# A change to a kernel

A Trainium2 kernel in raw Bass. Each change is traced through the code before it is run; then its result is given, and at the end why.

## The inputs

From the reference program:

~~~python
kernel_name = 'mk_adj_resnorm_d4_adj_512_6e130a'
~~~

The reference program's inputs, by name, type and shape:

~~~text
x: float32 [128, 64, 512]
adj: int32 [64, 64]
L0_gnn_W: float32 [512, 1024]
L0_gnn_b: float32 [512]
L1_gnn_W_heads: float32 [4, 512, 512]
L1_gnn_a_heads: float32 [4, 1024]
L1_gnn_W_out: float32 [2048, 512]
L1_gnn_a_out: float32 [1024]
L1_gnn_w1: float32 [512, 512]
L1_gnn_b1: float32 [512]
L1_gnn_w2: float32 [512, 512]
L1_gnn_b2: float32 [512]
L1_gnn_ln_gamma: float32 [512]
L1_gnn_ln_beta: float32 [512]
L2_gnn_W: float32 [512, 512]
L2_gnn_a_src: float32 [512]
L2_gnn_a_dst: float32 [512]
L3_gnn_W: float32 [512, 512]
L3_gnn_a_src: float32 [512]
L3_gnn_a_dst: float32 [512]
~~~

## The kernel

This version passes the check below. Parts that the changes do not touch are left out, as marked.

~~~python
from contextlib import ExitStack
import concourse.bass as bass
from concourse import mybir
F32 = mybir.dt.float32
F32R = mybir.dt.float32r
I32 = mybir.dt.int32
ALU = mybir.AluOpType
ACT = mybir.ActivationFunctionType
AX_X = mybir.AxisListType.X
P = 128
D = 512
KC = D // P
NODES = 64
# ... lines 14 to 19 left out
def ge(eng, sem, value):
    if not isinstance(value, int) or value > 0:
        eng.wait_ge(sem, value)
def capped(n, most):
    return min(n, most) if isinstance(n, int) else n
def split_passes(hi_lhs, lo_lhs, hi_rhs, lo_rhs):
    return ((hi_lhs, hi_rhs), (hi_lhs, lo_rhs), (lo_lhs, hi_rhs))
def product(nc, out, lhs, rhs, chunks, first=True, last=True):
    n = len(chunks)
    for c, (kl, kr) in enumerate(chunks):
        passes = split_passes(lhs[0][:, kl, :], lhs[1][:, kl, :], rhs[0][:, kr, :], rhs[1][:, kr, :])
        for q, (a, b) in enumerate(passes):
            ins = nc.tensor.matmul(out, a, b, start=first and c == 0 and q == 0,
                                   stop=last and c == n - 1 and q == 2)
    return ins
class Attention:
    def __init__(self, nc, mem, ctx, name, heads, slope, scores_psum, turned_psum, mask=None, f_parts=1):
        def sb(n, shape, dt=F32):
            return mem.enter_context(nc.sbuf_tensor(f"{name}_{n}", shape, dt))
        def sem(n):
            return ctx.enter_context(nc.semaphore(f"{name}_{n}"))
# ... lines 41 to 43 left out
        self.turned_psum = turned_psum
# ... lines 45 to 53 left out
        self.turned = sb("turned", [P, heads, P])
        self.pause = sb("pause", [P, 1])
        self.zeroed = sem("zeroed")
        self.f_ready, self.diag_ready, self.scores_done = sem("f_ready"), sem("diag_ready"), sem("scores_done")
        self.summed, self.leaky, self.masked = sem("summed"), sem("leaky"), sem("masked")
        self.peaked, self.exp_ready, self.inverted = sem("peaked"), sem("exp_ready"), sem("inverted")
        self.prob_ready, self.turned_done, self.turned_ready = (
            sem("prob_ready"), sem("turned_done"), sem("turned_ready"))
    def pool_zero(self, nc):
        nc.gpsimd.memset(self.turned[:], 0.0).then_inc(self.zeroed, 1)
# ... lines 64 to 103 left out
    def pool_prob(self, nc, pool, t):
# ... lines 105 to 107 left out
        for g in range(2):
            ins = nc.gpsimd.tensor_tensor(self.prob[:, :, g, :], self.ex[:],
                                          self.inv[:, :, None].to_broadcast([P, self.heads, NODES]), ALU.mult)
        ins.then_inc(self.prob_ready, 1)
    def pe_turn(self, nc, pe, t, ident):
        pe.wait_ge(self.prob_ready, t + 1)
        ge(pe, self.turned_ready, 2 * t)
        for h in range(self.heads):
            ins = nc.tensor.transpose(self.turned_psum[:, h, :],
# ... lines 117 to 125 left out
class HeadAttention:
# ... lines 127 to 129 left out
        def sem(n):
            return ctx.enter_context(nc.semaphore(f"{name}_{n}"))
# ... lines 132 to 139 left out
        self.turned = sb("turned", [P, 2, HEADS, NODES])
        self.pause = sb("pause", [P, 1])
        self.f_ready = [sem("f_ready0"), sem("f_ready1")]
        self.diag_ready, self.scores_done = sem("diag_ready"), sem("scores_done")
# ... lines 144 to 146 left out
        self.turned_done, self.turned_ready = sem("turned_done"), sem("turned_ready")
# ... lines 148 to 158 left out
    def dve_before_exp(self, nc, dve, t, p, j, fill):
# ... lines 160 to 175 left out
        nc.vector.tensor_tensor(self.e1, self.e2, self.peak[:, :, None].to_broadcast(self.shape),
                                ALU.subtract).then_inc(self.shifted, 1)
    def act_exp(self, nc, act, t):
# ... lines 179 to 181 left out
        nc.scalar.activation(self.ex, self.e1, ACT.Exp).then_inc(self.exp_ready, 1)
# ... lines 183 to 188 left out
    def pool_prob(self, nc, pool, t):
        pool.wait_ge(self.inverted, t + 1)
        ge(pool, self.turned_done, t)
        for g in range(2):
            ins = nc.gpsimd.tensor_tensor(self.prob[:, :, g, :], self.ex,
                                          self.inv[:, :, None].to_broadcast(self.shape), ALU.mult)
        ins.then_inc(self.prob_ready, 1)
    def pe_turn(self, nc, pe, t, ident):
        pe.wait_ge(self.prob_ready, t + 1)
        ge(pe, self.turned_ready, 2 * t)
        for h in range(HEADS):
            ins = nc.tensor.transpose(self.turned_psum[:, h, :],
                                      self.prob[:, h, :, :].rearrange("p g j -> p (g j)"), ident[:])
        ins.then_inc(self.turned_done, 1)
    def act_turned(self, nc, act, t, p, j, agg_done):
        act.wait_ge(self.turned_done, t + 1)
        ge(act, agg_done, 4 * (p - 1) + 2 + j + 1)
        for g in range(2):
            r = slice(g * NODES, (g + 1) * NODES)
            nc.scalar.copy(self.turned[r, j, :, :], self.turned_psum[r, :, r]).then_inc(self.turned_ready, 1)
# ... lines 209 to 212 left out
        def sem(n):
            return ctx.enter_context(nc.semaphore(f"{name}_{n}"))
# ... lines 215 to 248 left out
class SlotAttention:
    def __init__(self, nc, ctx, name, slot, cols, scores_psum, turned_psum):
        def sem(n):
            return ctx.enter_context(nc.semaphore(f"{name}_{n}"))
        def piece(at, width):
            return slot[:, at:at + width].rearrange("p (h n) -> p h n", h=1)
# ... lines 255 to 269 stand in the diff
        ge(act, self.inverted, t)
        nc.scalar.activation(self.ex[:, 0, :], self.e2[:, 0, :], ACT.Exp, bias=self.peak,
                             accum_out=self.total).then_inc(self.exp_ready, 1)
    def pe_turn(self, nc, pe, t, ident):
        pe.wait_ge(self.prob_ready, t + 1)
        ge(pe, self.turned_ready, 2 * t)
        nc.tensor.transpose(self.turned_psum[:, 0, :], self.prob[:, 0, :, :].rearrange("p g j -> p (g j)"),
# ... lines 277 to 287 stand in the diff
            return ctx.enter_context(nc.semaphore(f"{name}_{n}"))
        self.shifted = shifted
# ... lines 290 to 317 left out
def gnn_stack_kernel(nc, x, x_turned, adj, W0T, b0, Wh, ah, Wo, ao, w1, b1, w2, b2, gamma, beta,
                     W2, a2s, a2d, W3, a3s, a3d, out):
    B, N, _ = x.shape
    T = B * N // P
# ... lines 322 to 331 left out
    with ExitStack() as top:
        def sb(n, shape, dt=F32):
            return top.enter_context(nc.sbuf_tensor(n, shape, dt))
        def sem(n):
            return top.enter_context(nc.semaphore(n))
# ... lines 337 to 358 left out
        att_stored = sem("att_stored")
        stage_loaded = sem("stage_loaded")
        with ExitStack() as ctx:
            def sb(n, shape, dt=F32):
                return ctx.enter_context(nc.sbuf_tensor(n, shape, dt))
            def sem(n):
                return ctx.enter_context(nc.semaphore(n))
            XR, UN = 2, 4
            GROUP = 2 * KC
            WP = 2
# ... lines 369 to 387 left out
            wj_psum = ctx.enter_context(nc.psum_tensor("wj_psum", [P, D], F32))
            wi_psum = [ctx.enter_context(nc.psum_tensor(f"wi_psum{b}", [P, D], F32)) for b in range(2)]
            nb_psum = [ctx.enter_context(nc.psum_tensor(f"nb_psum{b}", [P, D], F32)) for b in range(2)]
            junk = ctx.enter_context(nc.psum_tensor("junk0", [P, D], F32))
            early_turn = ctx.enter_context(nc.psum_tensor("early_turn", [P, KC, P], F32))
# ... lines 393 to 439 left out
            def _(sp):
# ... lines 441 to 443 left out
                for k in range(2 * KC // WP):
                    piece = (k * WP + KC) % (2 * KC) * P
# ... lines 446 to 701 left out
            def _(pe):
                def products(t, r):
# ... lines 704 to 707 left out
                    for part in range(2):
# ... lines 709 to 711 left out
                        ins = product(nc, wj_psum[:], xT[b], w0, chunks, first=part == 0, last=part == 1)
                    ins.then_inc(wj_done, 1)
                    ge(pe, own_ready, t - 1)
                    for part in range(2):
# ... lines 716 to 718 left out
                        ins = product(nc, wi_psum[b][:], xT[b], w0, chunks, first=part == 0, last=part == 1)
# ... lines 720 to 733 left out
                def turn_early(i):
# ... lines 735 to 737 left out
                    for c in range(KC):
                        ins = nc.tensor.transpose(early_turn[:, c, :], early_x[:, c * P:(c + 1) * P], ident[:])
                    ins.then_inc(early_turned, 1)
                def dots_early(i):
                    pe.wait_ge(early_kept, i + 1)
                    for c in range(KC):
                        ins = nc.tensor.matmul(early_f.rearrange("p (k h) -> p k h", k=2), early_xT[:, c, :],
# ... lines 745 to 761 left out
        with ExitStack() as ctx:
# ... lines 763 to 765 left out
            def sem(n):
                return ctx.enter_context(nc.semaphore(n))
            def pb(n, shape):
                return ctx.enter_context(nc.psum_tensor(n, shape, F32))
            PAIRS = T // 2
# ... lines 771 to 777 left out
            who = [sb(f"who{j}", [P, D]) for j in range(2)]
            attT = sb("attT", [P, D])
# ... lines 780 to 785 left out
            agg = pb("agg", [P, 2, D])
            hp = [pb(f"hp{b}", [P, D]) for b in range(2)]
            wop = [pb(f"wop{j}", [P, D]) for j in range(2)]
            smallp = pb("smallp", [P, D])
            shared = pb("shared", [P, D])
# ... lines 791 to 800 left out
            agg_done, y_hi_ready, y_lo_ready = sem("agg_done"), sem("y_hi_ready"), sem("y_lo_ready")
# ... lines 802 to 804 left out
            wo_done, who_ready, fo_part, uo_done, exo_ready, nego_ready, att_ready = (
                sem("wo_done"), sem("who_ready"), sem("fo_part"), sem("uo_done"), sem("exo_ready"),
                sem("nego_ready"), sem("att_ready"))
# ... lines 808 to 810 left out
            R = 4
# ... lines 812 to 822 left out
            att = [late(f"att{b}", [P, D]) for b in range(2)]
            x1 = [late(f"x1r{b}", [P, D]) for b in range(2)]
            x1b, y, z1 = late("x1b", [P, D]), late("y", [P, D]), late("z1", [P, D])
            x2 = [late(f"x2_{r}", [P, D]) for r in range(R)]
            cols = late("cols", [P, D])
            x3 = [late(f"x3_{r}", [P, D]) for r in range(R)]
# ... lines 829 to 836 left out
            g2_rows, g2_terms, g2_z = late("g2_v_row", [P, 2, D]), late("g2_terms", [P, 2, D]), late("g2_z", [P, D])
            diag_v = [late(f"diag_v{k}", [P, KC, P]) for k in range(2)]
# ... lines 839 to 846 stand in the diff
                def __init__(self, name, q, agg, small, sums, own, at, rows, terms, aggS, z):
                    self.q, self.agg, self.sums = q, agg, sums
                    self.att = SlotAttention(nc, ctx, name, own, cols[:, at:at + 64], small[:, 0:NODES],
                                             small[:, NODES:NODES + P].rearrange("p (h n) -> p h n", h=1))
                    self.norm = SlotNorm(nc, ctx, name + "_n", cols[:, at + 64:at + 128], shifted=True)
                    self.v_row, self.terms, self.aggS, self.z = rows, terms, aggS, z
                    self.agg_done, self.agg_hi_ready, self.agg_lo_ready = (
# ... lines 854 to 856 left out
                    self.diag_v_ready, self.v_spread, self.v_ready, self.terms_ready = (
                        sem(name + "_diag_v_ready"), sem(name + "_v_spread"), sem(name + "_v_ready"),
# ... lines 859 to 865 stand in the diff
            att_loaded = [sem(f"att_loaded{b}") for b in range(2)]
            x1_loaded = [sem(f"x1_loaded{b}") for b in range(2)]
# ... lines 868 to 875 left out
            def run(eng, step, first=-2):
                for p in range(first, 2):
                    step(p)
                with eng.Fori(2, PAIRS - 2) as p:
# ... lines 880 to 885 stand in the diff
                return not isinstance(p, int) or 0 < p < PAIRS
            def later(p):
                return not isinstance(p, int) or p > 0
            def by_head(bank):
                return bank.rearrange("p (h c n) -> p h c n", h=2, c=KC)
            def run3(eng, step, ahead=1):
                stop = T // R - ahead
                for n in range(2, 2 * R):
                    step(n, n % R)
# ... lines 895 to 900 left out
            def live(n, lag):
                return not isinstance(n, int) or 0 <= n - lag < T
# ... lines 903 to 912 left out
            def _(sp):
                for j in range(2):
                    sp.dma_start(xa[j][:], rows(x1_rows, j)).then_inc(xa_loaded[j], 16)
                for b in range(2):
                    sp.wait_ge(x1_out[b], 16 * PAIRS)
# ... lines 918 to 928 left out
                def store_halves(s, j):
# ... lines 930 to 932 left out
                    sp.dma_start(rows(att_lo_rows, s), who[j][:]).then_inc(att_lo_stored, 16)
# ... lines 934 to 936 left out
                def store_natural(s):
                    sp.wait_ge(att_b2_made, s + 1)
                    sp.dma_start(rows(att_rows, s), attT[:]).then_inc(att_stored, 16)
# ... lines 940 to 1017 left out
            def _(pool):
# ... lines 1019 to 1095 left out
                def diag3(g, t):
                    pool.wait_ge(g.att.f_ready, 2 * t + 1)
                    ge(pool, g.att.scores_done, t)
                    nc.gpsimd.tensor_tensor(g.att.diag[:, 0, :], i64[:],
                                            g.att.f[:, 0:1].to_broadcast([P, NODES]), ALU.mult
                                            ).then_inc(g.att.diag_ready, 1)
# ... lines 1102 to 1105 left out
                def step3(n, r):
# ... lines 1107 to 1116 left out
                    if live(n, 3):
                        g2.norm.pool_rstd(nc, pool, n - 3, g2.x_ready, norm_consts)
                    if live(n, 1):
                        for k in range(2):
                            products3(g2, n - 1, k, x2[(r - 1) % R][:], x2_ready)
                        diag3(g2, n - 1)
                    if live(n, 3):
                        for k in range(2):
                            products3(g3, n - 3, k, x3[(r - 3) % R][:], g2.x_ready)
                    if isinstance(n, int) and n == 2:
# ... lines 1127 to 1136 stand in the diff
                pool.wait_ge(rows_loaded, 32)
                shift_x1(0, 0)
                ao_.pool_prob(nc, pool, 2 * m + 1)
                n_y.pool_rstd(nc, pool, 0, z1_ready, norm_consts)
                n_1.pool_rstd(nc, pool, 0, x2_ready, norm_consts)
                for k in range(2):
                    products3(g2, 0, k, x2[0][:], x2_ready)
                diag3(g2, 0)
                shift_x1(1, 1)
                split_att(2 * m, 0)
                pool.wait_ge(wo_done, 8 * PAIRS)
                run3(pool, step3)
            @block.scalar
            def _(act):
                def dots(t, p, j, ks):
                    for k in ks:
# ... lines 1153 to 1157 left out
                        nc.scalar.activation(terms[:, k % TR, :], terms[:, k % TR, :], ACT.Identity,
                                             accum_out=at.f[:, j, k:k + 1]).then_inc(at.f_ready[j], 1)
                def y_hi(p, q, j, side):
# ... lines 1161 to 1163 left out
                    own = slice(j * P, (j + 1) * P)
# ... lines 1165 to 1167 left out
                def exp(k, half):
                    act.wait_ge(h_done, 2 * k + half + 1)
                    ge(act, hT_lo_ready, 2 * (k - 1) + half + 1)
                    nc.scalar.activation(ex[half][:], hp[half][:], ACT.Exp).then_inc(ex_ready, 1)
                def h_hi(k, half):
                    act.wait_ge(hv_ready, 2 * k + half + 1)
                    ge(act, wo_done, 2 * (k - 1) + half + 1)
                    nc.scalar.copy(hT[0][:, 2 * half:2 * half + 2, :].rearrange("p c n -> p (c n)"), ex[half][:]
                                   ).then_inc(hT_hi_ready, 1)
                def keep_wo(m, j):
# ... lines 1178 to 1183 stand in the diff
                    nc.scalar.activation(attT[:], shared[:], ACT.Exp).then_inc(exo_ready, 1)
                def split_att(s, pairs_done):
                    act.wait_ge(att_ready, s + 1)
                    act.wait_ge(ao_.f_ready, 2 * pairs_done)
                    ge(act, att_hi_stored, 16 * s)
                    nc.scalar.copy(att_hi[:], attT[:]).then_inc(att_hi_made, 1)
                def keep_v(ks):
                    for k in ks:
                        act.wait_ge(v_spread, k + 1)
                        nc.scalar.copy(v_row[:, k, :], wop[k % 2][:]).then_inc(v_ready, 1)
# ... lines 1194 to 1322 left out
                keep_v([2])
                run(act, step, first=0)
# ... lines 1325 to 1331 stand in the diff
                def dot3(g, t, k):
                    ge(act, (g.att.diag_ready, g.att.summed)[k], t)
                    act.wait_ge(g.terms_ready, 2 * t + k + 1)
                    nc.scalar.activation(g.terms[:, k, :], g.terms[:, k, :], ACT.Identity,
                                         accum_out=g.att.f[:, k:k + 1]).then_inc(g.att.f_ready, 1)
# ... lines 1337 to 1340 left out
                def prob3(g, t):
                    act.wait_ge(g.att.gated, t + 1)
                    ge(act, g.att.turned_done, t)
                    nc.scalar.activation(g.att.prob[:, 0, :, :],
                                         g.att.ex[:, 0, None, :].to_broadcast([P, 2, NODES]),
                                         ACT.Identity, scale=g.att.inv[:]).then_inc(g.att.prob_ready, 1)
                def keep_att(n):
                    act.wait_ge(att_turned, n + 1)
                    ge(act, y_ready, n)
                    nc.scalar.copy(att_n[:], turn_h.rearrange("p c n -> p (c n)")).then_inc(att_kept, 1)
                def h1_relu(i, r, bank=hp[1]):
# ... lines 1352 to 1354 left out
                    for c in range(2):
                        own = slice(c * 2 * P, (c + 1) * 2 * P)
                        ins = nc.scalar.activation(h1[:, own], bank[:, own], ACT.Relu,
                                                   bias=b1_col[:, first + c:first + c + 1])
                    ins.then_inc(h1_ready, 1)
                def h1_hi(i, r):
                    _, own, b = halves(i, r)
                    act.wait_ge(h1_ready, i + 1)
                    ge(act, y_done, whole(i, r) - 2)
                    nc.scalar.copy(h1T[b][0][:, own, :].rearrange("p c n -> p (c n)"), h1[:]
                                   ).then_inc(h1T_hi_ready, 1)
                def weights_hi(k):
# ... lines 1367 to 1370 left out
                    for c in range(KC):
                        nc.scalar.copy(w_hi[:, k * KC + c, :], stage[k % 2][:, c, :]).then_inc(w_hi_parts, 1)
                def keep_rows(g):
                    for s in range(2):
                        act.wait_ge(g.v_spread, s + 1)
                        nc.scalar.copy(g.v_row[:, s, :], g.wide[s][:]).then_inc(g.v_ready, 1)
                def step3(n, r):
                    if live(n, 4):
# ... lines 1379 to 1384 stand in the diff
                        g2.att.act_exp(nc, act, n - 2)
                    if live(n, 4):
                        dot3(g3, n - 4, 1)
                    if live(n, 6):
                        ge(act, res_stored, 16 * (n - 6))
                        normalise3(g3.norm, n - 6, g3.z[:], res[:], g3.x_ready)
                    if live(n, 2):
                        prob3(g2, n - 2)
                    if live(n, -2):
                        h1_relu(n + 2, r + 2)
# ... lines 1395 to 1420 stand in the diff
                        weights_hi(3)
                m = PAIRS - 1
                h_hi(4 * m + 3, 1)
                act.wait_ge(h_done, 8 * PAIRS)
                weights_hi(0)
                out_exp(2 * m - 1)
# ... lines 1427 to 1430 left out
                h1_hi(0, 0)
# ... lines 1432 to 1435 left out
                h1_hi(1, 1)
                ao_.act_turned(nc, act, 2 * m)
                weights_hi(1)
# ... lines 1439 to 1445 stand in the diff
                act.wait_ge(terms_ready, NV * (T - EARLY))
                keep_rows(g2)
                ao_.act_turned(nc, act, 2 * m + 1)
                normalise3(n_1, 0, z1[:], x2[0][:], x2_ready)
                split_att(2 * m, PAIRS)
                keep_att(2)
                dot3(g2, 0, 0)
                weights_hi(2)
                dot3(g2, 0, 1)
                run3(act, step3)
            @block.vector
            def _(dve):
# ... lines 1458 to 1465 left out
                def y_lo(p, q, j, side):
                    dve.wait_ge(y_hi_ready, 2 * (4 * p + 2 * q + j) + side + 1)
                    own = slice(j * P, (j + 1) * P)
                    nc.vector.tensor_tensor(
# ... lines 1470 to 1472 left out
                        ALU.subtract).then_inc(y_lo_ready, 1)
# ... lines 1474 to 1480 left out
                def h_lo(k, half):
                    dve.wait_ge(hT_hi_ready, 2 * k + half + 1)
                    own = slice(2 * half, 2 * half + 2)
                    nc.vector.tensor_tensor(hT[1][:, own, :].rearrange("p c n -> p (c n)"), ex[half][:],
                                            hT[0][:, own, :].bitcast(F32).rearrange("p c n -> p (c n)"),
                                            ALU.subtract).then_inc(hT_lo_ready, 1)
                def out_f(s, j, junk=junk, fresh_junk=False):
# ... lines 1488 to 1494 left out
                    nc.vector.tensor_tensor_reduce(
                        out=junk, in0=who[j][:], in1=ao_row[:, 0, :], scale=1.0, scalar=0.0,
                        op0=ALU.mult, op1=ALU.add, accum_out=ao_.f[:, 1:2]).then_inc(fo_part, 1)
                    dve.wait_ge(fo_part, s + 1)
                    nc.vector.tensor_tensor_reduce(
                        out=junk, in0=who[j][:], in1=ao_row[:, 1, :], scale=1.0, scalar=0.0,
                        op0=ALU.mult, op1=ALU.add, accum_out=ao_.f[:, 0:1]).then_inc(ao_.f_ready, 1)
                def out_elu(s):
                    dve.wait_ge(exo_ready, s + 1)
# ... lines 1504 to 1509 stand in the diff
                    k = 4 * p
                    if pair(m):
# ... lines 1512 to 1591 left out
                def weights_lo(k):
                    for c in range(KC):
                        dve.wait_ge(w_hi_parts, k * KC + c + 1)
                        nc.vector.tensor_tensor(w_lo[:, k * KC + c, :], stage[k % 2][:, c, :],
                                                w_hi[:, k * KC + c, :].bitcast(F32), ALU.subtract
                                                ).then_inc(w_lo_parts, 1)
                def diagonals(g, k):
                    for s in range(2):
                        first = (HEADS + k - 2) * KC
                        nc.vector.tensor_tensor(diag_v[s][:], ident[:, None, :].to_broadcast([P, KC, P]),
                                                v_cols[:, first:first + KC, s:s + 1].to_broadcast([P, KC, P]),
# ... lines 1603 to 1610 stand in the diff
                    dve.wait_ge(a.f_ready, 2 * t + 2)
                    nc.vector.scalar_tensor_tensor(a.e1[:, 0, :], a.scores_psum, a.f[:, 1:2], bias23[:],
                                                   ALU.add, ALU.add).then_inc(a.summed, 1)
                def leaky(g, t):
                    a = g.att
# ... lines 1616 to 1619 left out
                def peak(g, t):
                    dve.wait_ge(g.att.leaky, t + 1)
                    nc.vector.tensor_reduce(g.att.peak[:], g.att.e2[:], AX_X, ALU.max, negate=True
                                            ).then_inc(g.att.peaked, 1)
# ... lines 1624 to 1639 left out
                def h1_lo(i, r):
                    _, own, b = halves(i, r)
                    dve.wait_ge(h1T_hi_ready, i + 1)
                    nc.vector.tensor_tensor(h1T[b][1][:, own, :].rearrange("p c n -> p (c n)"), h1[:],
                                            h1T[b][0][:, own, :].bitcast(F32).rearrange("p c n -> p (c n)"),
                                            ALU.subtract).then_inc(h1T_lo_ready, 1)
                def first_norm(t):
# ... lines 1647 to 1654 left out
                    nc.vector.scalar_tensor_tensor(y[:], y[:], n_y.mv[:, 0:1], gamma_row[:],
                                                   ALU.subtract, ALU.mult).then_inc(scaled, 1)
# ... lines 1657 to 1662 left out
                    dve.wait_ge(z1_ready, t + 1)
                    n_1.dve_stats(nc, dve, t, z1[:])
                    n_1.dve_mean(nc, dve, t, x2_ready)
# ... lines 1666 to 1681 stand in the diff
                        peak(g3, n - 4)
                    if live(n, 3):
# ... lines 1684 to 1695 stand in the diff
                        g3.norm.dve_mean(nc, dve, n - 5, g3.x_ready)
                    if isinstance(n, int) and n == 2:
                        out_elu(T - 1)
                    if isinstance(n, int) and n == 3:
                        weights_lo(3)
                m = PAIRS - 1
                h_lo(4 * m + 3, 1)
                dve.wait_ge(h_done, 8 * PAIRS)
# ... lines 1704 to 1724 left out
                for s in range(2):
                    dve.wait_ge(g2.v_spread, s + 1)
# ... lines 1727 to 1729 left out
            def _(pe):
                def aggregate(p, q, j):
                    pe.wait_ge(at.turned_ready, 2 * (2 * p + j + 1))
                    pe.wait_ge(xa_loaded[j], 16 * p + 16)
                    ge(pe, y_lo_ready, 2 * (4 * p + 2 * q + j))
                    for c in range(KC):
                        for g in range(2):
                            own = slice(g * NODES, (g + 1) * NODES)
                            ins = nc.tensor.matmul(by_head(agg[:, g, :])[:, :, c, :],
                                                   xa[j][own, c * P:(c + 1) * P],
                                                   at.turned[own, j, 2 * q:2 * q + 2, :], start=True, stop=True)
                    ins.then_inc(agg_done, 1)
                def project(p, h):
                    k = 4 * p + h
                    side = h % 2
                    pe.wait_ge(y_lo_ready, 2 * (4 * p + 2 * (h // 2) + 1) + side + 1)
                    for half in range(2):
                        ge(pe, hv_ready, 2 * (k - 1) + half + 1)
                        for s in range(2):
                            f = slice((2 * half + s) * P, (2 * half + s + 1) * P)
                            for c in range(KC):
                                passes = split_passes(big_hi[:, h * KC + c, f], big_lo[:, h * KC + c, f],
                                                      yT[0][:, side, c, :], yT[1][:, side, c, :])
                                for i, (a, b) in enumerate(passes):
                                    ins = nc.tensor.matmul(hp[half][:, s * 2 * P:(s + 1) * 2 * P], a, b,
                                                           start=c == 0 and i == 0, stop=c == KC - 1 and i == 2)
                        ins.then_inc(h_done, 1)
                def out_part(m, h, c):
                    k = 4 * m + h
                    pe.wait_ge(hT_lo_ready, 2 * k + c // 2 + 1)
                    for j in range(2):
                        if h == 0 and c == 0:
                            ge(pe, who_ready, 2 * (m - 1) + j + 1)
                        own = slice(j * P, (j + 1) * P)
                        w = (HEADS + h) * KC + c
                        passes = split_passes(hT[0][:, c, own], hT[1][:, c, own], big_hi[:, w, :], big_lo[:, w, :])
                        for i, (a, b) in enumerate(passes):
                            ins = nc.tensor.matmul(wop[j][:], a, b, start=h == 0 and c == 0 and i == 0,
                                                   stop=h == HEADS - 1 and c == KC - 1 and i == 2)
                    if c % 2 == 1:
                        ins.then_inc(wo_done, 1)
                def out_sums(s, j):
                    pe.wait_ge(ao_.turned_ready, 2 * s + 2)
                    for c in range(KC):
                        ins = nc.tensor.matmul(shared[:, c * P:(c + 1) * P], who[j][:, c * P:(c + 1) * P],
                                               ao_.turned[:, 0, :], start=True, stop=True)
                    ins.then_inc(uo_done, 1)
# ... lines 1777 to 1782 left out
                def step(p):
# ... lines 1784 to 1822 left out
                    if pair(m):
                        pe.wait_ge(at.summed, capped(2 * p + 4, T))
# ... lines 1825 to 1832 left out
                    if pair(m):
                        pe.wait_ge(ao_.turned_ready, 2 * (2 * m + 1))
# ... lines 1835 to 1837 left out
                    if pair(m):
                        pe.wait_ge(at.turned_ready, capped(2 * (2 * p + 4), 2 * T))
# ... lines 1840 to 1855 left out
                    if pair(m):
                        pe.wait_ge(att_ready, 2 * m + 1)
                        out_sums(2 * m + 1, 1)
                    if pair(p + 2):
                        ge(pe, ao_.turned_ready, 2 * (2 * m + 2))
# ... lines 1861 to 1863 left out
                spread_v([1])
                aggregate(0, 0, 1)
# ... lines 1866 to 1877 stand in the diff
                        pe.wait_ge(g.agg_lo_ready, t + 1)
                        ge(pe, g.z_ready, t)
                        if isinstance(t, int) and t == 0:
                            pe.wait_ge(w_lo_parts, g.q + KC)
                            pe.wait_ge(g.v_ready, 2)
                    ins = product(nc, g.sums[:], g.aggS, (w_hi, w_lo),
                                  [(c, g.q + c) for c in range(2 * part, 2 * part + 2)],
                                  first=part == 0, last=part == 1)
                    if part == 1:
                        ins.then_inc(g.sums_done, 1)
                def spread(g, t):
                    pe.wait_ge(g.att.diag_ready, t + 1)
                    ge(pe, g.att.turned_ready, 2 * t)
                    nc.tensor.matmul(g.att.scores_psum, same_graph[:], g.att.diag[:, 0, :],
                                     start=True, stop=True).then_inc(g.att.scores_done, 1)
                def turn_att(n, r):
                    pe.wait_ge(att_loaded[r % 2], loads(n, r))
                    pe.wait_ge(h1_ready, 1 if isinstance(n, int) and n == 0 else capped(n + 2, T))
                    for c in range(KC):
                        ins = nc.tensor.transpose(turn_h[:, c, :], att[r % 2][:, c * P:(c + 1) * P], ident[:])
                    ins.then_inc(att_turned, 1)
                def first_half(i, r, bank=hp[1]):
                    first, _, b = halves(i, r)
                    pe.wait_ge(attS_loaded[b], pair_loads(i, r))
                    ge(pe, att_kept, i - 1)
                    for s in range(2):
                        f = slice((first + s) * P, (first + s + 1) * P)
                        for c in range(KC):
                            passes = split_passes(w_hi[:, c, f], w_lo[:, c, f],
                                                  attS[b][0][:, c, :], attS[b][1][:, c, :])
                            for q, (x, y) in enumerate(passes):
                                ins = nc.tensor.matmul(bank[:, s * 2 * P:(s + 1) * 2 * P], x, y,
                                                       start=c == 0 and q == 0, stop=c == KC - 1 and q == 2)
                    ins.then_inc(h1_done, 1)
                def second_product(n, r, part):
# ... lines 1913 to 1916 left out
                    own = slice(r % 2 * P, r % 2 * P + P)
                    ins = product(nc, bank_b[:], [half[:, :, own] for half in h1T[b]], (w_hi, w_lo),
                                  [(c, KC + c) for c in range(2 * part, 2 * part + 2)],
                                  first=part == 0, last=part == 1)
                    if part == 1:
                        ins.then_inc(y_done, 1)
                def spread_rows(g):
                    for s in range(2):
                        pe.wait_ge(g.diag_v_ready, s + 1)
# ... lines 1926 to 1969 stand in the diff
                    out_part(m, 3, c)
                pe.wait_ge(hv_ready, 8 * PAIRS)
                pe.wait_ge(w_lo_parts, KC)
                first_half(0, 0)
                pe.wait_ge(at.summed, T)
                ao_.pe_scores(nc, pe, 2 * m, same_graph)
                first_half(1, 1, hp[0])
                turn_att(0, 0)
# ... lines 1978 to 1984 stand in the diff
                second_product(0, 0, 0)
                second_product(0, 0, 1)
                turn_att(1, 1)
                first_half(3, 3)
                pe.wait_ge(who_ready, 2 * PAIRS)
                spread_rows(g2)
# ... lines 1991 to 1995 left out
                pe.wait_ge(y_lo_ready, 8 * PAIRS)
                pe.wait_ge(ao_.turned_ready, 2 * T)
# ... lines 1998 to 2001 left out
def kernel(**inputs):
# ... lines 2003 to 2008 left out
    for name in _INS:
# ... lines 2010 to 2015 left out
        if name == 'x':
            n_rows, width = a.size // a.shape[-1], a.shape[-1]
            turned = _np.ascontiguousarray(a.reshape(n_rows // P, P, width // P, P).transpose(0, 3, 2, 1)
# ... lines 2019 to 2027 left out
~~~

## The check

Each version is built for the chip and then run in the instruction-level simulator with its race detector on. The run must end, and the outputs must be finite and agree with the reference within bounds. A version can fail by a data race, a semaphore race, a deadlock, NaN or inf, wrong values, a read of memory that it has not written, or a refusal by the build. The simulator fills memory that was never written with NaN and refuses most reads of bytes that still belong to an earlier tile.

## Change 1, to the kernel above

~~~diff
--- before.py
+++ after.py
@@ -255,15 +255,13 @@
         self.scores_psum, self.turned_psum = scores_psum, turned_psum
         self.diag, self.e1, self.e2, self.ex = (piece(k * NODES, NODES) for k in range(4))
         self.prob = slot[:, 4 * NODES:6 * NODES].rearrange("p (h g n) -> p h g n", h=1, g=2)
-        self.turned = piece(6 * NODES, P)
+        self.turned = piece(6 * NODES, NODES)
         self.f, self.peak, self.total, self.inv = cols[:, 0:2], cols[:, 8:9], cols[:, 16:17], cols[:, 24:25]
-        self.zeroed, self.f_ready, self.diag_ready = sem("zeroed"), sem("f_ready"), sem("diag_ready")
+        self.f_ready, self.diag_ready = sem("f_ready"), sem("diag_ready")
         self.scores_done, self.summed, self.leaky = sem("scores_done"), sem("summed"), sem("leaky")
         self.peaked, self.exp_ready, self.inverted = sem("peaked"), sem("exp_ready"), sem("inverted")
         self.gated, self.prob_ready = sem("gated"), sem("prob_ready")
         self.turned_done, self.turned_ready = sem("turned_done"), sem("turned_ready")
-    def pool_zero(self, nc):
-        nc.gpsimd.memset(self.turned, 0.0).then_inc(self.zeroed, 1)
     def act_exp(self, nc, act, t):
         ge(act, self.prob_ready, t)
         act.wait_ge(self.peaked, t + 1)
@@ -277,11 +275,9 @@
                             ident[:]).then_inc(self.turned_done, 1)
     def act_turned(self, nc, act, t):
         act.wait_ge(self.turned_done, t + 1)
-        if isinstance(t, int) and t == 0:
-            act.wait_ge(self.zeroed, 1)
         for g in range(2):
             r = slice(g * NODES, (g + 1) * NODES)
-            nc.scalar.copy(self.turned[r, :, r], self.turned_psum[r, :, r]).then_inc(self.turned_ready, 1)
+            nc.scalar.copy(self.turned[r, :, :], self.turned_psum[r, :, r]).then_inc(self.turned_ready, 1)
 class SlotNorm:
     def __init__(self, nc, ctx, name, cols, shifted=False):
         def sem(n):
@@ -839,8 +835,9 @@
             g2_own, g3_own = late("g2_own", [P, D]), late("g3_own", [P, D])
             still_out, b1_col = late("still_out", [P, 552]), late("b1_col", [P, KC])
             bank_b, turn_h = hp[0], hp[1][:].rearrange("p (c n) -> p c n", c=KC)
-            agg_2, agg_3 = (bank.rearrange("p (c n) -> p c n", c=KC) for bank in (agg[:, 0, :], shared[:]))
-            small_2, small_3 = agg[:, 1, :], smallp[:]
+            agg_2, agg_3 = (agg[:, :, q * KC * NODES:(q + 1) * KC * NODES].rearrange("p g (c n) -> p g c n", c=KC)
+                            for q in range(2))
+            small_2, small_3 = shared[:], smallp[:]
             n_y = SlotNorm(nc, ctx, "ny", cols[:, 0:64])
             n_1 = SlotNorm(nc, ctx, "n1", cols[:, 64:128], shifted=True)
             class Gat:
@@ -859,7 +856,7 @@
                         sem(name + "_terms_ready"))
             g2 = Gat("g2", 2 * KC, agg_2, small_2, wop[0], g2_own, 128, g2_rows, g2_terms, g2_agg, g2_z)
             g3 = Gat("g3", 3 * KC, agg_3, small_3, wop[1], g3_own, 256, g3_rows, g3_terms, g3_agg, g3_z)
-            g2.wide, g3.wide = wop, (wop[1], shared)
+            g2.wide, g3.wide = wop, (wop[1], smallp)
             weights = (w1, w2, W2, W3)
             w_loaded = [sem(f"w_loaded{b}") for b in range(2)]
             w_hi_parts, w_lo_parts, rows_loaded = sem("w_hi_parts"), sem("w_lo_parts"), sem("rows_loaded")
@@ -880,6 +877,10 @@
                     step(p)
                 for p in range(PAIRS - 2, PAIRS):
                     step(p)
+            def by_graph(x):
+                return x.rearrange("p c (g n) -> p g c n", g=2)
+            def turned_att():
+                return attT[:].rearrange("p (c g n) -> p g c n", c=KC, g=2)
             def pair(p):
                 return not isinstance(p, int) or 0 <= p < PAIRS
             def fresh(p):
@@ -1127,10 +1128,8 @@
                         split_att(T - 1, 1)
                 m = PAIRS - 1
                 split_att(2 * m - 1, 1)
-                g2.att.pool_zero(nc)
                 pool.wait_ge(h_done, 8 * PAIRS)
                 pool.wait_ge(at.turned_done, T)
-                g3.att.pool_zero(nc)
                 ao_.pool_diag(nc, pool, 2 * m, i64)
                 ao_.pool_prob(nc, pool, 2 * m)
                 ao_.pool_diag(nc, pool, 2 * m + 1, i64)
@@ -1178,6 +1177,10 @@
                     act.wait_ge(wo_done, 8 * m + 8)
                     ge(act, att_lo_stored, 16 * (2 * (m - 1) + j + 1))
                     nc.scalar.copy(who[j][:], wop[j][:]).then_inc(who_ready, 1)
+                def last_exp(s):
+                    act.wait_ge(uo_done, s + 1)
+                    act.wait_ge(att_stored, 16 * s)
+                    nc.scalar.activation(turned_att(), agg_2, ACT.Exp).then_inc(exo_ready, 1)
                 def out_exp(s):
                     act.wait_ge(uo_done, s + 1)
                     ge(act, att_stored, 16 * s)
@@ -1325,7 +1328,7 @@
                 def agg_hi3(g, t):
                     act.wait_ge(g.agg_done, t + 1)
                     ge(act, g.sums_done, t)
-                    nc.scalar.copy(g.aggS[0][:], g.agg[:]).then_inc(g.agg_hi_ready, 1)
+                    nc.scalar.copy(by_graph(g.aggS[0][:]), g.agg).then_inc(g.agg_hi_ready, 1)
                 def turned3(g, t):
                     ge(act, g.agg_done, t)
                     g.att.act_turned(nc, act, t)
@@ -1379,6 +1382,8 @@
                         dot3(g3, n - 4, 0)
                     if live(n, 0) and not (isinstance(n, int) and n == 2):
                         keep_att(n)
+                    if live(n, 3):
+                        agg_hi3(g2, n - 3)
                     if live(n, 5):
                         agg_hi3(g3, n - 5)
                     if live(n, 2):
@@ -1395,26 +1400,25 @@
                     if live(n, 1):
                         ge(act, g2.z_ready, n - 4)
                         normalise3(n_1, n - 1, z1[:], x2[(r - 1) % R][:], x2_ready)
+                    if live(n, -2):
+                        h1_hi(n + 2, r + 2)
                     if live(n, 2):
                         turned3(g2, n - 2)
-                    if live(n, -2):
-                        h1_hi(n + 2, r + 2)
+                    if live(n, 1):
+                        dot3(g2, n - 1, 0)
                     if live(n, 4):
                         g3.att.act_exp(nc, act, n - 4)
-                    if live(n, 2):
-                        agg_hi3(g2, n - 2)
+                    if live(n, 1):
+                        dot3(g2, n - 1, 1)
                     if live(n, 4):
                         prob3(g3, n - 4)
-                        turned3(g3, n - 4)
-                    if live(n, 1):
-                        dot3(g2, n - 1, 0)
                     if live(n, 3):
                         ge(act, g3.z_ready, n - 6)
                         normalise3(g2.norm, n - 3, g2.z[:], x3[(r - 3) % R][:], g2.x_ready)
-                    if live(n, 1):
-                        dot3(g2, n - 1, 1)
+                    if live(n, 4):
+                        turned3(g3, n - 4)
                     if isinstance(n, int) and n == 2:
-                        out_exp(T - 1)
+                        last_exp(T - 1)
                         split_att(T - 1, PAIRS)
                     if isinstance(n, int) and n == 3:
                         keep_rows(g3)
@@ -1439,7 +1443,7 @@
                 h1_relu(2, 2)
                 h1_hi(2, 2)
                 ao_.act_exp(nc, act, 2 * m + 1)
-                out_exp(2 * m)
+                last_exp(2 * m)
                 keep_att(1)
                 h1_relu(3, 3)
                 h1_hi(3, 3)
@@ -1504,6 +1508,9 @@
                     nc.vector.tensor_scalar(attT[:], attT[:], 1.0, -1.0, ALU.min, ALU.add
                                             ).then_inc(nego_ready, 1)
                     dve.wait_ge(nego_ready, s + 1)
+                    if isinstance(s, int) and s >= T - 2:
+                        nc.vector.tensor_tensor(turned_att(), agg_2, turned_att(), ALU.max).then_inc(att_ready, 1)
+                        return
                     nc.vector.tensor_tensor(attT[:], shared[:], attT[:], ALU.max).then_inc(att_ready, 1)
                 def step(p):
                     m = p - 1
@@ -1603,8 +1610,8 @@
                                                 ALU.mult).then_inc(g.diag_v_ready, 1)
                 def agg_lo(g, t):
                     dve.wait_ge(g.agg_hi_ready, t + 1)
-                    nc.vector.tensor_tensor(g.aggS[1][:], g.agg[:], g.aggS[0][:].bitcast(F32), ALU.subtract
-                                            ).then_inc(g.agg_lo_ready, 1)
+                    nc.vector.tensor_tensor(by_graph(g.aggS[1][:]), g.agg, by_graph(g.aggS[0][:].bitcast(F32)),
+                                            ALU.subtract).then_inc(g.agg_lo_ready, 1)
                 def scores(g, t):
                     a = g.att
                     dve.wait_ge(a.scores_done, t + 1)
@@ -1666,16 +1673,20 @@
                 def step3(n, r):
                     if live(n, 1) and not (isinstance(n, int) and n == 2):
                         first_norm(n - 1)
+                    if live(n, 3):
+                        agg_lo(g2, n - 3)
+                    if live(n, 5):
+                        agg_lo(g3, n - 5)
                     if live(n, 2):
                         scores(g2, n - 2)
                         leaky(g2, n - 2)
                         peak(g2, n - 2)
-                    if live(n, 5):
-                        agg_lo(g3, n - 5)
                     if live(n, 1):
                         second_norm(n - 1)
                     if live(n, 2):
                         after_exp(g2, n - 2)
+                    if live(n, -2):
+                        h1_lo(n + 2, r + 2)
                     if live(n, 4):
                         scores(g3, n - 4)
                         leaky(g3, n - 4)
@@ -1684,12 +1695,8 @@
                         residual(g2, n - 3, x2[(r - 3) % R][:])
                         stats(g2, n - 3)
                         g2.norm.dve_mean(nc, dve, n - 3, g2.x_ready)
-                    if live(n, -2):
-                        h1_lo(n + 2, r + 2)
                     if live(n, 4):
                         after_exp(g3, n - 4)
-                    if live(n, 2):
-                        agg_lo(g2, n - 2)
                     if live(n, 5):
                         residual(g3, n - 5, x3[(r - 5) % R][:])
                         stats(g3, n - 5)
@@ -1866,12 +1873,21 @@
                 at.pe_scores(nc, pe, 2, same_graph)
                 spread_v([2])
                 run(pe, step, first=0)
+                def last_sums(s, j):
+                    pe.wait_ge(ao_.turned_ready, 2 * s + 2)
+                    for c in range(KC):
+                        for b in range(2):
+                            own = slice(b * NODES, (b + 1) * NODES)
+                            ins = nc.tensor.matmul(agg_2[:, b, c, :], who[j][own, c * P:(c + 1) * P],
+                                                   ao_.turned[own, 0, own], start=True, stop=True)
+                    ins.then_inc(uo_done, 1)
                 def aggregate3(g, t, x):
                     pe.wait_ge(g.att.turned_ready, 2 * t + 2)
-                    ge(pe, g.agg_lo_ready, t)
                     for c in range(KC):
-                        ins = nc.tensor.matmul(g.agg[:, c, :], x[:, c * P:(c + 1) * P], g.att.turned[:, 0, :],
-                                               start=True, stop=True)
+                        for b in range(2):
+                            own = slice(b * NODES, (b + 1) * NODES)
+                            ins = nc.tensor.matmul(g.agg[:, b, c, :], x[own, c * P:(c + 1) * P],
+                                                   g.att.turned[own, 0, :], start=True, stop=True)
                     ins.then_inc(g.agg_done, 1)
                 def project3(g, t, part):
                     if part == 0:
@@ -1926,44 +1942,46 @@
                         nc.tensor.matmul(g.wide[s][:], ones[:], diag_v[s][:].rearrange("p c n -> p (c n)"),
                                          start=True, stop=True).then_inc(g.v_spread, 1)
                 def step3(n, r):
+                    if isinstance(n, int) and n == 3:
+                        pe.wait_ge(att_ready, T)
+                    if live(n, 5):
+                        ge(pe, g2.agg_lo_ready, capped(n - 3, T))
+                        ge(pe, g3.agg_lo_ready, n - 5)
+                        aggregate3(g3, n - 5, x3[(r - 5) % R])
+                    if live(n, 3):
+                        ge(pe, g2.agg_lo_ready, n - 3)
+                        aggregate3(g2, n - 3, x2[(r - 3) % R])
                     if live(n, 0) and not (isinstance(n, int) and n == 2):
                         turn_att(n, r)
-                    if live(n, 3):
-                        project3(g2, n - 3, 0)
                     if isinstance(n, int) and n == 2:
                         first_half(n + 2, r + 2)
                     if live(n, 2):
                         spread(g2, n - 2)
-                    if live(n, 5):
-                        aggregate3(g3, n - 5, x3[(r - 5) % R])
+                    if live(n, -2) and not (isinstance(n, int) and n == 2):
+                        first_half(n + 2, r + 2)
                     if live(n, 3):
+                        project3(g2, n - 3, 0)
                         project3(g2, n - 3, 1)
                     if live(n, 4):
                         spread(g3, n - 4)
-                    if live(n, -2) and not (isinstance(n, int) and n == 2):
-                        first_half(n + 2, r + 2)
                     if live(n, 5):
                         project3(g3, n - 5, 0)
-                    if isinstance(n, int) and n < 5:
+                    if isinstance(n, int) and n == 2:
                         second_product(n, r, 0)
                         second_product(n, r, 1)
-                    if isinstance(n, int) and n == 2:
                         pe.wait_ge(att_ready, T - 1)
-                        out_sums(T - 1, 1)
+                        last_sums(T - 1, 1)
                     if isinstance(n, int) and n == 3:
-                        pe.wait_ge(att_ready, T)
                         spread_rows(g3)
                     if live(n, 2):
                         g2.att.pe_turn(nc, pe, n - 2, ident)
                     if live(n, 5):
                         project3(g3, n - 5, 1)
-                    if live(n, 2):
-                        aggregate3(g2, n - 2, x2[(r - 2) % R])
-                    if live(n, 0) and not (isinstance(n, int) and n < 5):
+                    if live(n, 0) and not (isinstance(n, int) and n == 2):
                         second_product(n, r, 0)
                     if live(n, 4):
                         g3.att.pe_turn(nc, pe, n - 4, ident)
-                    if live(n, 0) and not (isinstance(n, int) and n < 5):
+                    if live(n, 0) and not (isinstance(n, int) and n == 2):
                         second_product(n, r, 1)
                 m = PAIRS - 1
                 for c in range(KC):
@@ -1978,7 +1996,8 @@
                 pe.wait_ge(at.turned_ready, 2 * T)
                 ao_.pe_turn(nc, pe, 2 * m, ident)
                 first_half(2, 2)
-                out_sums(2 * m, 0)
+                pe.wait_ge(y_lo_ready, 8 * PAIRS)
+                last_sums(2 * m, 0)
                 pe.wait_ge(ao_.turned_ready, 2 * (2 * m + 1))
                 ao_.pe_scores(nc, pe, 2 * m + 1, same_graph)
                 pe.wait_ge(w_lo_parts, 2 * KC)
~~~

### Trace

1. The hunks in order.
- `SlotAttention`: `turned` narrows to `[P,1,64]`; `zeroed`, `pool_zero` and its wait go; `act_turned` writes `turned[r,:,:]`.
- `agg_2`, `agg_3` become column halves of both banks of `agg`; `small_2` moves to `shared`; `g3.wide[1]` to `smallp`.
- New views `by_graph`, `turned_att`.
- Pool: two `pool_zero` calls go.
- ACT: `last_exp` reads `agg_2`; `agg_hi3(g2)` moves to lag 3; `step3` is reordered.
- DVE: `out_elu` reads `agg_2` for `s >= T-2`; `agg_lo` uses `by_graph`, and moves to the top of the step.
- PE: `last_sums` is added; `aggregate3` splits by graph and loses its `agg_lo_ready` wait, which moves to the callers; `step3` is reordered; a `y_lo_ready` wait is added.

2. Layout. `agg` is `[128,2,512]` fp32: `agg[:,0,:]` is bank A, `agg[:,1,:]` bank B, 2 KiB each. `KC*NODES` = 256, so `agg_2` holds columns 0..255 and `agg_3` columns 256..511 of both banks, on all 128 partitions. The Trainium skill (PSUM — Partial Sum Buffer) states that two different engines in one bank and quadrant collide even on disjoint columns, and even read against read. Every access to `agg_2` must therefore be ordered against every access to `agg_3` from another engine.

3. Shapes and zeroing. `x[own, cP:(c+1)P]` is `[64,128]`, `turned[own,0,:]` is `[64,64]`, the output `[128,64]`. Row tile b writes bank b, so the two row tiles never share a bank; `aggregate` has this form too. Each matmul has `start=True, stop=True`, which clears bits and leaves the other half's data. The two copies fill rows 0..63 and 64..127 across all 64 columns, so no byte of `turned` needs zeroing. The removed `zeroed` wait guarded only the memset. `by_graph` gives `[p,g,c,n]`, equal to `g.agg`.

4. PE writes against readers. Step n waits `g2.agg_lo_ready >= n-3` and `g3.agg_lo_ready >= n-5`. At n=7 these are 4 and 2: `agg_lo(g2,3)` and `agg_lo(g3,1)`, both from DVE step 6. Each followed its `agg_hi3` through `agg_hi_ready`. All step 6 readers are finished before PE writes. At n=3 there is no earlier reader of g2; `att_ready >= T` covers `out_elu(T-1)` on `agg_2`. At n=4, `g2.agg_lo_ready >= 1`. At the last step n=T+4, `capped(T+1,T)` = T is reachable, and `n-5` = T-1. Old contents are safe from overwrite.

5. Readers against PE writes of the same step. PE issues `aggregate3(g3,n-5)` first and `aggregate3(g2,n-3)` second. ACT runs `agg_hi3(g2,n-3)`, waiting `g2.agg_done >= n-2`, before `agg_hi3(g3,n-5)`. Matmuls complete in program order, so `g2.agg_done` covers the g3 writes as well. The g3 copy starts behind that wait on the ACT queue. For n > T+2 only g3 is live and its own `agg_done` serves. PE against ACT closes on `act.wait_ge(g.agg_done, t + 1)`.

6. ACT against DVE within a step. Does anything keep DVE's read of `agg_2` apart from ACT's read of `agg_3`? Take n=5, the first step with both:
- ACT: `agg_hi3(g2,2)` increments `g2.agg_hi_ready` to 3. Next comes `agg_hi3(g3,0)` with `act.wait_ge(g3.agg_done, 1)`, already met, and `ge(act, g3.sums_done, 0)`, which emits nothing. ACT begins reading columns 256..511 of banks A and B.
- DVE: `agg_lo(g2,2)` has only `dve.wait_ge(g.agg_hi_ready, t + 1)`, that is `g2.agg_hi_ready >= 3`, then reads columns 0..255 of banks A and B.
The end of the same ACT copy releases both reads. ACT does not wait on `g2.agg_lo_ready`; DVE does not wait on `g3.agg_hi_ready` until the following `agg_lo(g3,0)`. The DVE instruction before is in `first_norm(4)`; part of it is left out, but it precedes `agg_lo(g2,2)` and cannot have been written for this new layout by this diff. At n=7, `g3.sums_done >= 2` comes from PE step 6 and orders nothing here. The pair is unordered at every n from 5 to T+2. Before the change g2 used `agg[:,0,:]` and g3 used `shared`, different banks, so the conflict is new.

7. `last_sums`. It writes `agg_2` after `y_lo_ready >= 8*PAIRS`. The count: `y_lo` waits on index `2*(4p+2q+j)+side+1`, at p=PAIRS-1, q=j=side=1 equal to 8*PAIRS, so all earlier readers of `agg` are done. `ao_.turned[own,0,own]` is the diagonal block that `Attention` writes. `last_exp(T-2)` waits `uo_done >= T-1`; `out_elu` follows through `exo_ready`; `last_sums(T-1,1)` waits `att_ready >= T-1`. `turned_att()` maps `(c g n)`, the column order `out_sums` produced: c*128 + g*64 + n. Values agree. The DVE max reads one PSUM input, which is legal.

8. `shared` as `small_2`. Its last old use is `out_sums(T-3,1)`, read by `out_exp(T-3)` and `out_elu(T-3)`. `spread(g2,0)` at n=2 waits on `g2.att.diag_ready`, behind `dot3(g2,0,0)` on ACT, which comes after `split_att(2*m, PAIRS)` and its wait `att_ready >= T-1`. DVE increments in order, so `out_elu(T-3)` is covered.

9. `smallp` as `g3.wide[1]`. `spread_rows(g3)` writes it at n=3; `keep_rows(g3)` reads it at ACT n=3; `spread(g3,0)` at n=4 waits on `diag_ready`, behind `dot3(g3,0,0)` at ACT n=4, after `keep_rows`. `dot3`'s `f_ready` increment comes behind `keep_rows`' copies on ACT and covers them; `dot3` also depends on `products3(g3)`, whose waits are left out. No finding is drawn.

10. Cycles. PE n=3 waits `att_ready >= T`, from `out_elu(T-1)` at the end of DVE step 2, which needs `last_exp(T-1)` at the end of ACT step 2. ACT step 2 needs `first_half(4)`, `spread(g2,0)`, `last_sums(T-1)` and `pe_turn(g2,0)`, all in PE step 2. `pe_turn(g2,0)` needs `prob3(g2,0)`, early in ACT step 2. In the steady state, PE step n needs `turned3(g2,n-3)` and `turned3(g3,n-5)` from ACT step n-1, and those need the `pe_turn` calls of PE step n-1. `turn_att(n)` now follows the aggregates, and `keep_att(n)` precedes `agg_hi3` on ACT, forward in both queues. `first_half(n+2)` waits `att_kept >= n+1`, met by `keep_att(n)`, which waits `y_ready >= n` from `first_norm(n-1)` at the top of DVE step n, itself behind `second_product(n-1)` of PE step n-1. `project3(g2,n-3)` waits on `agg_lo(g2,n-3)`, next on DVE. The printed lines show no cycle.

11. Weighing. Shapes, values and semaphore counts hold, and no deadlock appears in the printed lines. The fault found is step 6: ScalarE's `agg_hi3(g3,0)` and VectorE's `agg_lo(g2,2)` read the same two banks on the same quadrants with no semaphore between them, first at n=5, on every schedule. The forecast is a PSUM bank conflict. Should read against read go unreported, no other fault was established.

Verdict before the run: it fails with a data race (chance of passing: 30 in 100).

### Result

The version failed with a data race.

~~~text
PsumBankConflict: PSUM bank conflict (core 0): DVE READ(agg) and the earlier Activation READ(agg) both use PSUM bank 0, partitions 0-31, and nothing orders them: the earlier instruction is Activation instruction #2180 and engine DVE is only synchronized with Activation instructions through #2179.
Prior Instruction I-6240 : ACT TensorCopy wait:S[g3_agg_done]>=1 out=[dt.float32r@g3_agg_hi_set:[[512, 128], [64, 2], [128, 4], [1, 64]]] in=[dt.float32@agg_set+256:[[1024, 128], [512, 2], [1, 256]]]  update:S[g3_agg_hi_ready]++1
Current Instruction I-8152 : DVE TensorTensor wait:S[g2_agg_hi_ready]>=3 out=[dt.float32r@g2_agg_lo_set:[[512, 128], [64, 2], [128, 4], [1, 64]]] in=[dt.float32@agg_set:[[1024, 128], [512, 2], [1, 256]], dt.float32@g2_agg_hi_set:[[512, 128], [64, 2], [128, 4], [1, 64]]] op=AluOpType.subtract  update:S[g2_agg_lo_ready]++1
~~~

## Trying a fix

Step 6 found this fault. The message's Activation #2180, `I-6240`, is `agg_hi3(g3, 0)` (`agg_set+256`); DVE `I-8152` is `agg_lo(g2, 2)`, whose `S[g2_agg_hi_ready]>=3` covers ACT only through #2179. A repair can finish one read before the other; a wait before the ACT copy does so.

~~~diff
--- before.py
+++ after.py
@@ -1386,4 +1386,5 @@
                         agg_hi3(g2, n - 3)
                     if live(n, 5):
+                        ge(act, g2.agg_lo_ready, capped(n - 2, T))
                         agg_hi3(g3, n - 5)
                     if live(n, 2):
~~~

At n=5 ACT waits for count 3, the end of `agg_lo(g2, 2)`; the cap holds the count at T when g2 has ended. The reverse pair is closed by PE's `g3.agg_lo_ready` wait before the next aggregates. No new cycle is expected, since the following `act_exp(g2)` already needs `peak(g2)`, which stands behind both `agg_lo` calls on DVE. The remaining risk is a hidden second fault in the reordered steps or the moved banks. Chance of passing: 76 in 100.

The patched version passed the check.

The run confirms that the wait orders the reported pair in the simulator; the patched version was not run on a chip. It cures the fault and gives up the overlap of ScalarE's g3 copy with VectorE's g2 subtraction. "the following `act_exp(g2)`" fails at n=T+2: `live(n, 2)` is false there, though `agg_lo(g2, T - 1)` still runs near the top of VectorE's step. No cycle arises there, because that call waits only for `g2.agg_hi_ready`, which the ScalarE copy just before the new wait raises.

## Why change 1 failed

The rule comes from the Trainium skill, PSUM — Partial Sum Buffer: two engines may not touch one bank and quadrant at once, read against read and disjoint columns included. Before the change g2 used `agg[:, 0, :]` and g3 used `shared`, so separate banks kept these reads apart.

On a chip the results would suffer when the reads overlap: that page reports status 1004 and mostly wrong read data (not run on a chip).

The trace in hindsight. The forecast of the trace was right. Step 6 decided it, with the pair and the first step at which it meets; step 2 supplied the rule. The doubt in step 11 is settled: read against read is reported.

Step 6 rested partly on a guess that the left-out lines of `first_norm` add no ordering; the message confirms that none orders this pair. Step 10 rested on left-out lines for `y_ready` and `second_product`. The patched version passes with those lines unchanged, which clears them for the simulator only. The trace named no second fault, and the run showed none.

To carry over. When a change packs two tensors into the same PSUM banks by column, list every engine's access to each bank and quadrant, reads included. Check that semaphore waits order every two accesses from different engines to one bank and quadrant, TensorE's writes included, across the two tensors and not only within one.
